# A change to a kernel

A Trainium2 kernel in raw Bass. Each change is traced through the code before it is run; then its result is given, and at the end why.

## The inputs

From the reference program:

~~~python
kernel_name = 'mk_adj_ffn_d1_adj_r2_c386f8'
~~~

The reference program's inputs, by name, type and shape:

~~~text
x: float32 [64, 128, 128]
adj: int32 [64, 128, 128]
L0_gnn_weight: float32 [3, 128, 128]
L0_gnn_w_ih: float32 [384, 128]
L0_gnn_w_hh: float32 [384, 128]
L0_gnn_b_ih: float32 [384]
L0_gnn_b_hh: float32 [384]
L0_ffn_W1: float32 [128, 512]
L0_ffn_b1: float32 [512]
L0_ffn_Wg: float32 [512, 8]
L0_ffn_bg: float32 [8]
L0_ffn_Wd: float32 [8, 512, 128]
L0_ffn_bd: float32 [8, 128]
~~~

## The kernel

This version passes the check below. Parts that the changes do not touch are left out, as marked.

~~~python
import concourse.bass as bass
from concourse import mybir
from contextlib import ExitStack
fp32 = mybir.dt.float32
f32r = mybir.dt.float32r
bf16 = mybir.dt.bfloat16
i32 = mybir.dt.int32
u32 = mybir.dt.uint32
ALU = mybir.AluOpType
ACT = mybir.ActivationFunctionType
AX = mybir.AxisListType
P = 128
GR = 4
NT = GR * P
LAYERS = 3
QUAD = 4
UNITS = QUAD * LAYERS
def build(nc, x, adj, W, w_ih, w_hh, b_ih, b_hh, W1, b1, Wg, bg, Wd, bd, out):
    GRAPHS = x.shape[0]
    GROUPS = GRAPHS // GR
    QUADS = GROUPS // QUAD
    TOK = GRAPHS * P
    HID = W1.shape[1]
    KC = HID // P
    CT = P // KC
    E = Wd.shape[0]
    EPS = 1e-5
    REGION = TOK + P
    ROW = P + 16
    MEAN, RSTD, PROB, TOKEN = P, P + 1, P + 2, P + 3
    SLOTS = (TOK + E * (P - 1)) // P
    SGROUPS = -(-SLOTS // GR)
    FINE = SGROUPS - 4
    RING = 6
    SETS = 4
    NOBODY = 1 << 20
    EARLY = 8
    ACT_ROWS = 3
    EARLY_SG = (EARLY * GR - E + 1) // GR
    EARLY_SLOTS = EARLY_SG * GR
    LATE_SLOTS = SLOTS - EARLY_SLOTS
    h_out = out.rearrange("a n c -> (a n) c")
    sorted_rows = nc.dram_tensor("sorted_rows", ((E + 1) * REGION, ROW), fp32).ap()
    SUB = 32
    QP = P // SUB
    ctx = ExitStack()
    with ctx:
        def sb(name, shape, dt=fp32):
            return ctx.enter_context(nc.sbuf_tensor(name, shape, dt))
        def sem(name):
            return ctx.enter_context(nc.semaphore(name))
        ident = sb("ident", [P, P])
        half = sb("half", [P, QUAD * GR])
        before = sb("before", [P, P], bf16)
        ones = sb("ones", [P, P], bf16)
# ... lines 56 to 72 left out
        A = sb("A", [P, QUAD, NT])
# ... lines 74 to 81 left out
        stats = sb("stats", [P, QUAD, GR, 6])
        mv = sb("mv", [P, QUAD, GR, 2])
        shift_by = sb("shift_by", [P, QUAD, GR])
        ids = sb("ids", [P, GRAPHS], i32)
        lgT = sb("lgT", [P, 2, GR, CT])
# ... lines 87 to 106 left out
        used = sb("used", [P, E + 1])
        room, shift = sb("room", [P, E]), sb("shift", [P, E])
        first_used = sb("first_used", [P, 1])
        tab = sb("tab", [P, 3])
# ... lines 111 to 115 left out
        HT = adj_f[:, 0:2 * KC * NT].rearrange("p (b k n) -> p b k n", b=2, k=KC)
# ... lines 117 to 121 left out
        bank = [ctx.enter_context(nc.psum_tensor(f"bank{i}", [P, NT], fp32)) for i in range(8)]
        pR, pZ, pGH, pGI, pAG, pT, pF, pX = bank
        WF = (pGI, pF, pX)
        LG = (pX, pAG)
        TAB = pF[0:1, P:4 * P]
# ... lines 127 to 143 left out
        band_in, hn_ok = [sem("band_in"), sem("band_in_odd")], sem("hn_ok")
        bn_ok, mv_ok, var_ok, rstd_ok, xn_ok, shift_ok = (
            sem(n) for n in ("bn_ok", "mv_ok", "var_ok", "rstd_ok", "xn_ok", "shift_ok"))
        diff_ok, zd_ok, htlo_ok = (sem(n) for n in ("diff_ok", "zd_ok", "htlo_ok"))
        g_bn, g_mv, g_rstd, g_xn, g_t, g_xhi, g_xlo, g_w1, g_h, g_lg, g_lgT = (
            sem("g_" + n) for n in ("bn", "mv", "rstd", "xn", "t", "xhi", "xlo", "w1", "h", "lg", "lgT"))
        g_dve, g_sh, g_oh, g_th, g_rk, g_prob, g_pos, g_out, g_pdve, g_place, g_base = (
            sem("g_" + n) for n in ("dve", "sh", "oh", "th", "rk", "prob", "pos", "out", "pdve", "place", "base"))
# ... lines 152 to 161 left out
        def hold(eng, s, value):
            if not isinstance(value, int) or value > 0:
                eng.wait_ge(s, value)
        def places(engine, row, sg, top):
            _, found = nc.values_load_multi_w_load_instructions(row[0:1, sg * GR:sg * GR + slots(sg)], engines=(engine,),
                                                                min_val=0, max_val=top)
            return found
        def settle(eng):
            eng.sem_inc(passed, 1)
        UN = UNITS * QUADS
        KINDS = {"all": (0, 1, 2), "first": (0,), "later": (1, 2), "inner": (0, 1), "last": (2,)}
        def layer(u):
            return (u % UNITS) // QUAD
        def exists(u):
            return 0 <= u < UN
        def first(u):
            return exists(u) and layer(u) == 0
        def made(kind, u):
            return sum(1 for v in range(u + 1) if layer(v) in KINDS[kind])
        def by_graph(o):
            return o.rearrange("p (s g e) -> p g s e", s=QP, g=GR)
        def banded(u):
            return (u // 2 + 1) * QP * 16
        def group(u):
            return (u // UNITS) * QUAD + u % QUAD
        def graph0(u):
            return group(u) * GR
        def ahead(s):
            return (3, 3, 2, 3) if s < 3 else (9, 8, 5, 2)
        STATS, SCALE, NORMAL, EDGES = range(4)
        EARLY_STATS = GROUPS - QUAD
        GATE_STATS = 3 + UNITS
        def before_gate(g):
            return GATE_STATS + (g // QUAD) * UNITS + (g % QUAD) * 2
        FIRST_STEPS = 3
        RETIRE = (6, 12)
        ACT_UNITS = 2
        FIRST_LOADS = GROUPS // 2
        FFN_WEIGHTS = UN - 9
        GATE_ROWS = UN - 7
        def landed(n, ways):
            return (n // ways + 1) * (GR * 16)
        def inside(s, n):
            return 0 <= s < n
        FFN_LOADS = 16 * (5 + KC)
        def slots(sg):
            return min(GR, SLOTS - sg * GR)
        def cols(sg):
            return slots(sg) * P
        def sent(n):
            return sum(slots(sg) for sg in range(SGROUPS) if sg % SETS == n)
# ... lines 213 to 217 left out
            def load_x(g):
                sp.dma_start(xres[:, g * GR:(g + 1) * GR, :], xv[:, g * GR:(g + 1) * GR, :]).then_inc(x_in[g % 2], 16)
            def load_adj(g):
                sp.dma_start(adj_i[:, g * GR:(g + 1) * GR, :], av[:, g * GR:(g + 1) * GR, :]).then_inc(adj_in[g % 2], 16)
# ... lines 222 to 226 left out
            def load_group(g):
                sp.wait_ge(x_in[g % 2], g // 2 * 16)
                sp.wait_ge(adj_in[g % 2], g // 2 * 16)
                load_x(g)
                load_adj(g)
            def state_banded(u):
                b = u % 2
                sp.wait_ge(h_ok, u + 1)
                hold(sp, hn_ok, u - 1)
                for q in range(QP):
                    sp.dma_start(bands[q * SUB:(q + 1) * SUB, b, :],
                                 hT[:, u % QUAD, q * P:(q + 1) * P]).then_inc(band_in[b], 16)
            def load_gate_weights(k):
                sp.dma_start(wg_sb[:, k, 0:E], Wg[k * P:(k + 1) * P, :]).then_inc(ffn_in, 16)
# ... lines 241 to 252 left out
                                 Wd.rearrange("e (k p) c -> p e k c", p=P)).then_inc(ffn_in, 16)
                if k == 2:
                    sp.dma_start(b1c[:], b1.rearrange("(k p) -> p k", p=P), allow_slow_non_contiguous=True).then_inc(ffn_in, 16)
                    sp.dma_start(bg_bc[:], bg.partition_broadcast(P)).then_inc(ffn_in, 16)
                if k == 3:
                    sp.dma_start(bd_bc[:], bd.rearrange("e c -> (e c)").partition_broadcast(P)).then_inc(ffn_in, 16)
                if inside(k, KC):
                    load_gate_weights(k)
            sp.wait_ge(c_gp, 8)
            sp.dma_start(sorted_rows[E * REGION:E * REGION + P, :], padrow[:]).then_inc(pad_ok, 16)
            def load_rows(sg):
                start = places(mybir.EngineType.SP, row_tab, sg, E * REGION)
                if sg >= RING:
                    sp.wait_ge(e_yo, (sg - RING + 1) * GR)
                for j in range(slots(sg)):
                    sp.dma_start(rows[:, sg % RING, j, :], sorted_rows[bass.ds(start[j], P), :]).then_inc(
                        e_in[sg % RING], 16)
            sp.wait_ge(tab_ok, 1)
            sp.wait_ge(g_early, EARLY * GR * 16)
            for sg in range(RING):
                load_rows(sg)
            sp.wait_ge(t_ends, 1)
            for e in range(E):
                end = sp.value_load(pad_tab[0:1, e:e + 1], min_val=e * REGION, max_val=e * REGION + TOK)
                sp.dma_start(sorted_rows[bass.ds(end, P), :], padrow[:]).then_inc(pad_ok, 16)
            for sg in range(RING, EARLY_SG):
                load_rows(sg)
            sp.wait_ge(tab_ok, 2)
            sp.wait_ge(g_late, (GROUPS - EARLY) * GR * 16)
            sp.wait_ge(pad_ok, (E + 1) * 16)
            for sg in range(EARLY_SG, SGROUPS):
                load_rows(sg)
            for n in range(SETS):
                sp.wait_ge(e_out[n], sent(n) * 16)
        @block.gpsimd
        def _(pool):
            nc.gpsimd.memset(ident[:], 0.0).then_inc(c_id, 1)
            nc.gpsimd.memset(ones[:], 1.0).then_inc(c_msk, 1)
            nc.gpsimd.memset(wg_sb[:], 0.0).then_inc(padded, 1)
            nc.gpsimd.memset(oh[:, :, GR, :], 0.0).then_inc(c_msk, 1)
            pool.wait_ge(c_id, 1)
            nc.gpsimd.affine_select(out=ident[:], in_=ident[:], compare_op=ALU.not_equal, fill=1.0, base=0,
                                    pattern=[[-1, P]], channel_multiplier=1).then_inc(c_id, 1)
            pool.wait_ge(c_msk, 2)
            nc.gpsimd.affine_select(out=before[:], in_=ones[:], compare_op=ALU.is_gt, fill=0.0, base=0,
                                    pattern=[[1, P]], channel_multiplier=-1).then_inc(c_msk, 1)
            nc.gpsimd.memset(half[:], -0.5).then_inc(c_gp, 1)
            nc.gpsimd.iota(ids[:], [[P, GRAPHS]], base=0, channel_multiplier=1).then_inc(c_gp, 1)
            nc.gpsimd.iota(iot[:], [[0, GR], [-1, E]], base=E, channel_multiplier=0).then_inc(c_gp, 1)
            nc.gpsimd.iota(ecap_i[:], [[1, E]], base=0, channel_multiplier=0).then_inc(c_gp, 1)
            nc.gpsimd.iota(tri_i[:], [[1, E], [-1, E]], base=0, channel_multiplier=0).then_inc(c_gp, 1)
            nc.gpsimd.iota(slot_i[:], [[0, 1]], base=0, channel_multiplier=1).then_inc(c_gp, 1)
            nc.gpsimd.memset(padrow[:, 0:TOKEN], 0.0).then_inc(c_gp, 1)
            nc.gpsimd.memset(padrow[:, TOKEN:ROW], float(NOBODY)).then_inc(c_gp, 1)
            pool.wait_ge(c_gp, 8)
            nc.gpsimd.memset(used[:, E:E + 1], 0.0).then_inc(t_zero, 1)
            nc.gpsimd.memset(xrow[:, :, TOKEN + 1:ROW], 0.0).then_inc(g_tok, 1)
            def old_state(u):
                g, b = u % QUAD, u % 2
                hold(pool, n_ok, made("all", u))
                nc.gpsimd.tensor_tensor(diff[:, b, :], hT[:, g, :], n_sb[:, b, :], ALU.subtract).then_inc(diff_ok, 1)
                hold(pool, diff_ok, made("all", u))
                nc.gpsimd.tensor_tensor(diff[:, b, :], z_sb[:, g, :], diff[:, b, :], ALU.mult).then_inc(zd_ok, 1)
            def residual(u):
                hold(pool, hn_ok, u + 1)
                gx = xres[:, graph0(u):graph0(u) + GR, :].rearrange("p g (i j) -> p g i j", j=QP)
                nc.gpsimd.tensor_tensor(gx, gx, hn[:, u % 2, :].rearrange("p (g j i) -> p g i j", g=GR, j=QP),
                                        ALU.add).then_inc(x1_ok, 1)
            def first_step(s):
                if s == 0:
                    row_scale(2)
                if s == 1:
                    row_scale(3)
                    old_state(0)
                if s == 2:
                    old_state(1)
                    state_low(0)
            def state_low(u):
                hold(pool, hthi_ok, made("inner", u))
                nc.gpsimd.tensor_tensor(hT_lo[:, u % QUAD, :], hT[:, u % QUAD, :], hT_hi[:, u % QUAD, :].bitcast(fp32),
                                        ALU.subtract).then_inc(htlo_ok, 1)
            def step_gnn(s):
                if exists(s - 1):
                    old_state(s - 1)
                u = s + ahead(s)[SCALE]
                if first(u):
                    row_scale(u)
                u = s - 2
                if exists(u) and layer(u) < LAYERS - 1:
                    state_low(u)
                u = s - 3
                if exists(u) and layer(u) == LAYERS - 1:
                    residual(u)
                if s in (2 * UNITS, 3 * UNITS, 4 * UNITS):
                    row_scales(s // UNITS - 2)
            def row_scale(u):
                var = mv[:, u % QUAD, :, 1]
                hold(pool, mv_ok, made("first", u))
                nc.gpsimd.tensor_scalar(var, var, EPS, None, ALU.add).then_inc(var_ok, 1)
                if u >= ACT_UNITS:
                    nc.gpsimd.tensor_scalar(shift_by[:, u % QUAD, :], mv[:, u % QUAD, :, 0], -1.0, None,
                                            ALU.mult).then_inc(shift_ok, 1)
                hold(pool, var_ok, made("first", u))
                nc.gpsimd.tensor_tensor(var, var, half[:, 0:GR], ALU.pow).then_inc(rstd_ok, 1)
                if u >= ACT_UNITS:
                    pool.wait_ge(shift_ok, 2 * (made("first", u) - ACT_UNITS) - 1)
                    pool.wait_ge(rstd_ok, made("first", u))
                    nc.gpsimd.tensor_tensor(shift_by[:, u % QUAD, :], shift_by[:, u % QUAD, :], var,
                                            ALU.mult).then_inc(shift_ok, 1)
            def row_scales(batch):
                var = xrow[:, batch * QUAD * GR:(batch + 1) * QUAD * GR, RSTD]
                pool.wait_ge(g_mv, (batch + 1) * QUAD)
                nc.gpsimd.tensor_scalar(var, var, EPS, None, ALU.add).then_inc(g_nw, 1)
                pool.wait_ge(g_nw, batch + 1)
                nc.gpsimd.tensor_tensor(var, var, half[:], ALU.pow).then_inc(g_rstd, 1)
                which = slice(batch * QUAD * GR, (batch + 1) * QUAD * GR)
                nc.gpsimd.tensor_scalar(gshift[:, which], xrow[:, which, MEAN], -1.0, None, ALU.mult).then_inc(g_shift, 1)
                pool.wait_ge(g_rstd, batch + 1)
                pool.wait_ge(g_shift, 2 * batch + 1)
                nc.gpsimd.tensor_tensor(gshift[:, which], gshift[:, which], var, ALU.mult).then_inc(g_shift, 1)
            def gate_step(s):
                g = s - 3
                if s == 5:
                    row_scales(QUADS - 1)
                if inside(g, GROUPS):
                    if g == 0:
                        pool.wait_ge(g_tok, 2)
                    pool.wait_ge(g_prob, g + 1)
                    pool.wait_ge(g_pos, g + 1)
                    settle(pool)
                    for j in range(GR):
                        nc.gpsimd.indirect_dma_start(
                            out=sorted_rows, out_offset=bass.IndirectOffsetOnAxis(ap=pos[:, g, j:j + 1], axis=0),
                            in_=xrow[:, g * GR + j, :], in_offset=None).then_inc(g_early if g < EARLY else g_late, 16)
            def step(s):
                if inside(s - 1, SGROUPS):
                    b = (s - 1) % SETS
                    pool.wait_ge(e_home, s)
                    for j in range(slots(s - 1)):
                        pool.wait_ge(e_yo, (s - 1) * GR + j + 1)
                        settle(pool)
                        nc.gpsimd.indirect_dma_start(
                            out=h_out, out_offset=bass.IndirectOffsetOnAxis(
                                ap=home[:, s - 1, j:j + 1], axis=0),
                            in_=yo[b][:, j, :], in_offset=None, bounds_check=TOK - 1, oob_is_err=False).then_inc(e_out[b], 16)
            row_scale(0)
            row_scale(1)
            for s in range(FIRST_STEPS):
                first_step(s)
            for s in range(FIRST_STEPS, UN + 3):
                step_gnn(s)
            for s in range(3, GROUPS + 3):
                gate_step(s)
            for s in range(1, SGROUPS + 1):
                step(s)
                if s in RETIRE:
                    nc.gpsimd.drain()
        @block.tensor
        def _(pe):
            def three(o, w_hi, w_lo, x_hi, x_lo, start, stop):
                nc.tensor.matmul(o, w_hi, x_hi, start=start, stop=False)
                nc.tensor.matmul(o, w_hi, x_lo, start=False, stop=False)
                return nc.tensor.matmul(o, w_lo, x_hi, start=False, stop=stop)
            def weight_turned(k, o, done):
                for j in range(3):
                    last = nc.tensor.transpose(o[:, j * P:(j + 1) * P], wraw[:, 3 * k + j, :], ident[:])
                last.then_inc(done, 1)
            def fused(l):
                nc.tensor.matmul(WF[l][:, 0:3 * P], wT[:, 3 + l, :], wT[:, 0:3, :].rearrange("p g e -> p (g e)"),
                                 start=True, stop=True).then_inc(wf_ps, 1)
            def unit_turned(u):
                hold(pe, xn_ok, made("first", u))
                hold(pe, h0_ok, made("first", u - 1))
                for j in range(GR):
                    last = nc.tensor.transpose(by_graph(pT[:])[:, j], xn[:, u % QUAD, j * P:(j + 1) * P],
                                               ident[:].rearrange("p (s e) -> p s e", s=QP))
                last.then_inc(t_ps, 1)
            def neighbours(u):
                if layer(u) == 0:
                    hold(pe, adj_ok, made("first", u))
                    rows_of = xn[:, u % QUAD, :]
                else:
                    hold(pe, hn_ok, u - QUAD + 1)
                    rows_of = hn[:, u % 2, :]
                for j in range(GR):
                    c = slice(j * P, (j + 1) * P)
                    last = nc.tensor.matmul(by_graph(pAG[:])[:, j], rows_of[:, c],
                                            A[:, u % QUAD, c].rearrange("p (s e) -> p s e", s=QP), start=True, stop=True)
                last.then_inc(ag_ps, 1)
            def rehearse(count):
                for _ in range(count):
                    nc.tensor.matmul(pAG[:], blank[:, 0:P], blank[:], start=True, stop=True)
# ... lines 445 to 462 left out
            def first_sums(s):
                hold(pe, h0hi_ok, made("first", s))
                for k, (o, freed) in enumerate(((pR, r_ok), (pZ, z_ok), (pGH, rhn_ok))):
                    hold(pe, freed, made("all", s - 1))
                    nc.tensor.matmul(o[:], whh_hi[:, k * P:(k + 1) * P], hT_hi[:, s, :], start=True, stop=False)
                for k, o in enumerate((pR, pZ, pGH)):
                    nc.tensor.matmul(o[:], whh_lo[:, k * P:(k + 1) * P], hT_hi[:, s, :], start=False, stop=False)
                hold(pe, h0lo_ok, made("first", s))
                for k, o in enumerate((pR, pZ, pGH)):
                    last = nc.tensor.matmul(o[:], whh_hi[:, k * P:(k + 1) * P], hT_lo[:, s, :], start=False, stop=(k == 2))
                last.then_inc(hh_ps, 1)
            def step_gnn(s):
# ... lines 475 to 477 left out
                elif exists(s):
                    if layer(s) == 0:
                        hold(pe, h0hi_ok, made("first", s))
                        hold(pe, h0lo_ok, made("first", s))
                    else:
                        hold(pe, hthi_ok, made("inner", s - 4))
                        hold(pe, htlo_ok, made("inner", s - 4))
                    for k, (o, freed) in enumerate(((pR, r_ok), (pZ, z_ok), (pGH, rhn_ok))):
                        hold(pe, freed, made("all", s - 1))
                        w = slice(k * P, (k + 1) * P)
                        last = three(o[:], whh_hi[:, w], whh_lo[:, w], hT_hi[:, g, :], hT_lo[:, g, :],
                                     start=True, stop=(k == 2))
# ... lines 490 to 495 left out
                if exists(s):
# ... lines 497 to 504 left out
                    for k, (o, done) in enumerate(((pR, r_ps), (pZ, z_ps), (pGI, in_ps))):
                        if k == 2:
                            hold(pe, cand_ok, made("all", s - 1))
                        w = slice(k * P, (k + 1) * P)
                        three(o[:], wf_hi[:, layer(s), w], wf_lo[:, layer(s), w], ag_hi[:, b, :], ag_lo[:, b, :],
                              start=(k == 2), stop=True).then_inc(done, 1)
                if exists(u):
                    neighbours(u)
            def turned(g):
                pe.wait_ge(g_xn_act, g + 1)
                if g >= ACT_ROWS:
                    pe.wait_ge(g_xn, g - ACT_ROWS + 1)
                hold(pe, g_xlo, g)
                for j in range(GR):
                    last = nc.tensor.transpose(pT[:, j * P:(j + 1) * P], xn[:, g % 4, j * P:(j + 1) * P], ident[:])
                last.then_inc(g_t, 1)
            HB = (pR, pZ, pGH, pGI)
            def hidden(xb, chunks, done, n=NT):
                for k in chunks:
                    w = slice(k * P, (k + 1) * P)
                    three(HB[k][:, 0:n], w1_hi[:, w], w1_lo[:, w], hT_hi[:, xb, 0:n], hT_lo[:, xb, 0:n],
                          start=True, stop=True).then_inc(done, 1)
# ... lines 527 to 584 left out
            def table(n):
                pe.wait_ge(t_made, n * 3)
                hold(pe, tab_ok, n - 1)
                for k in range(3):
                    last = nc.tensor.matmul(TAB[:, k * P:(k + 1) * P], tab[:, k:k + 1], ident[:],
                                            start=True, stop=True)
                last.then_inc(tab_ps, 1)
            def rows_ready(sg):
                pe.wait_ge(e_xhi, sg + 1)
                pe.wait_ge(e_xlo, sg + 1)
                hold(pe, e_h, sg * KC)
            def turned_rows(sg):
                pe.wait_ge(e_xn, sg * GR + slots(sg))
                for j in range(slots(sg)):
                    last = nc.tensor.transpose(pT[:, j * P:(j + 1) * P], xn[:, sg % 2, j * P:(j + 1) * P], ident[:])
                last.then_inc(e_t, 1)
            held = []
            def weights_at(sg):
                if sg == 0:
                    pe.wait_ge(tab_ok, 1)
                if sg == EARLY_SG:
                    pe.wait_ge(tab_ok, 2)
                return places(mybir.EngineType.PE, wd_tab, sg, (E - 1) * KC * P)
            def expert(sg, j, o, at):
                for k in range(KC):
                    last = nc.tensor.matmul(o, HT[:, sg % 2, k, j * P:(j + 1) * P], wd_sb[:, bass.ds(at + k * P, P)],
                                            start=(k == 0), stop=(k == KC - 1))
                return last
            def slot_alone(sg, j, at):
                n = sg * GR + j
                k = n - FINE * GR
                hold(pe, e_yb, n - 2 if k >= 3 else (0, (FINE - 1) * GR, FINE * GR)[k])
                expert(sg, j, YB[(n - FINE * GR) % 3][:, 0:P], at[j]).then_inc(e_y, 1)
            YB = (pF, pX, pAG)
            def step(s):
                if inside(s, SGROUPS):
                    rows_ready(s)
                    hidden(s % 2, (0, 1), e_w1)
                    at = weights_at(s - 1)
                    hidden(s % 2, (2, 3), e_w1)
                    if s == SGROUPS - 2:
                        held.append(weights_at(s))
                if inside(s + 1, SGROUPS):
                    turned_rows(s + 1)
                if inside(s - 1, SGROUPS):
                    o = (pX, pAG)[(s - 1) % 2]
                    if s - 1 < 2:
                        pe.wait_ge(g_lgT, GROUPS - 1 + (s - 1))
                    pe.wait_ge(e_h, s * KC)
                    if s - 1 < FINE:
                        hold(pe, e_yb, (s - 2) * GR)
                        for j in range(GR):
                            last = expert(s - 1, j, o[:, j * P:(j + 1) * P], at[j])
                        last.then_inc(e_y, GR)
                    else:
                        for j in range(GR):
                            slot_alone(s - 1, j, at)
            def last_rows():
                one, two = SGROUPS - 2, SGROUPS - 1
                at_one = held[0]
                rows_ready(two)
                slot_alone(one, 0, at_one)
                hidden(two % 2, (0,), e_w1, cols(two))
                at_two = weights_at(two)
                slot_alone(one, 1, at_one)
                hidden(two % 2, (1, 2), e_w1, cols(two))
                slot_alone(one, 2, at_one)
                hidden(two % 2, (3,), e_w1, cols(two))
                slot_alone(one, 3, at_one)
                pe.wait_ge(e_h, SGROUPS * KC)
                for j in range(slots(two)):
                    slot_alone(two, j, at_two)
            opening()
            for s in range(UN):
                step_gnn(s)
            for s in range(3):
                step_gnn(UN + s)
                gate_step(s)
            for s in range(3, GROUPS + 1):
                gate_step(s)
            step(1)
            gate_step(GROUPS + 1)
            step(2)
            table(2)
            for s in range(3, SGROUPS - 1):
                step(s)
            last_rows()
        @block.scalar
        def _(act):
            act.dma_start(wraw[:, 0:3, :], w_ih.rearrange("(g p) e -> p g e", p=P)).then_inc(ih_in, 16)
            act.dma_start(wraw[:, 6:9, :], W.rearrange("l d e -> d l e")).then_inc(wl_in, 16)
            act.dma_start(bi[:], b_ih.rearrange("(k p) -> p k", p=P), allow_slow_non_contiguous=True).then_inc(b_in, 16)
            act.dma_start(bh[:], b_hh.rearrange("(k p) -> p k", p=P), allow_slow_non_contiguous=True).then_inc(b_in, 16)
            def fused_high(l):
                act.wait_ge(wf_ps, l + 1)
                nc.scalar.activation(wf_hi[:, l, :], WF[l][:, 0:3 * P], ACT.Copy).then_inc(whi_done, 1)
            def opening():
                act.wait_ge(blank_ok, 1)
                nc.scalar.activation(wake[:], blank[:, 0:1], ACT.Sigmoid)
                act.wait_ge(ih_tr, 1)
                nc.scalar.activation(wT[:, 0:3, :].rearrange("p g e -> p (g e)"), pR[:, 0:3 * P], ACT.Copy).then_inc(wt_sb, 1)
                act.wait_ge(wl_tr, 1)
                nc.scalar.activation(wT[:, 3, :], pGH[:, 0:P], ACT.Copy).then_inc(wt_sb, 1)
                nc.scalar.activation(wT[:, 4:6, :].rearrange("p l (j i) -> p l j i", j=QP),
                                     pGH[:, P:3 * P].rearrange("p (l i j) -> p l j i", l=LAYERS - 1, j=QP),
                                     ACT.Copy).then_inc(wt_sb, 1)
                act.wait_ge(hh_tr, 1)
                nc.scalar.activation(whh_hi[:], pZ[:, 0:3 * P], ACT.Copy).then_inc(whi_done, 1)
                rows_turned_high(0)
            def new_state(u):
                hold(act, cand_ok, made("all", u))
                nc.scalar.activation(n_sb[:, u % 2, :], cand[:, u % 2, :], ACT.Tanh, bias=bi[:, 2:3]).then_inc(n_ok, 1)
            def normalise(u):
                act.wait_ge(shift_ok, 2 * (made("first", u) - ACT_UNITS))
                for j in range(GR):
                    last = nc.scalar.activation(xn[:, u % QUAD, j * P:(j + 1) * P], xres[:, graph0(u) + j, :], ACT.Identity,
                                                bias=shift_by[:, u % QUAD, j:j + 1], scale=mv[:, u % QUAD, j, 1:2])
                last.then_inc(xn_ok, 1)
            def gate_rows(g, part):
                act.wait_ge(g_shift, 2 * (g // QUAD + 1))
                for j in (2 * part, 2 * part + 1):
                    at = g * GR + j
                    last = nc.scalar.activation(xn[:, g % 4, j * P:(j + 1) * P], xres[:, at, :], ACT.Identity,
                                                bias=gshift[:, at:at + 1], scale=xrow[:, at, RSTD:PROB])
                if part == 1 or g >= ACT_ROWS:
                    last.then_inc(g_xn_act, 1)
            def rows_turned_high(u):
                hold(act, t_ps, made("first", u))
                nc.scalar.activation(hT_hi[:, u % QUAD, :], pT[:], ACT.Copy).then_inc(h0hi_ok, 1)
            def reset(u):
                hold(act, r_ps, made("all", u))
                nc.scalar.activation(r_sb[:, u % 2, :], pR[:], ACT.Sigmoid, bias=bsum[:, 0:1]).then_inc(r_ok, 1)
            def update(u):
                hold(act, z_ps, made("all", u))
                nc.scalar.activation(z_sb[:, u % QUAD, :], pZ[:], ACT.Sigmoid, bias=bsum[:, 1:2]).then_inc(z_ok, 1)
            def rows_turned(u):
                act.wait_ge(h0lo_ok, made("first", u))
                if u >= QUAD:
                    act.wait_ge(band_in[u % 2], banded(u - QUAD))
                nc.scalar.activation(hT[:, u % QUAD, :], pT[:], ACT.Copy).then_inc(h0_ok, 1)
            def neighbours_high(u):
                hold(act, ag_ps, made("all", u))
                nc.scalar.activation(ag_hi[:, u % 2, :], pAG[:], ACT.Copy).then_inc(aghi_ok, 1)
            def state_high(u):
                hold(act, h_ok, made("all", u))
                nc.scalar.activation(hT_hi[:, u % QUAD, :], hT[:, u % QUAD, :], ACT.Copy).then_inc(hthi_ok, 1)
            def first_step(s):
                u = s + 1
                neighbours_high(s)
                if s == 0:
                    fused_high(0)
                    rows_turned(0)
                if u >= ACT_UNITS:
                    normalise(u)
                rows_turned_high(u)
                if s == 0:
                    fused_high(1)
                    fused_high(2)
                    act.wait_ge(c_dv, 1)
                if s == 2:
                    new_state(1)
                reset(s)
                if s == 1:
                    new_state(0)
                    rows_turned(2)
                update(s)
                if s == 0:
                    rows_turned(1)
                if s == 2:
                    state_high(0)
                    rows_turned(3)
            def step_gnn(s):
                u = s + 1
                if exists(s):
                    neighbours_high(s)
                if exists(s - 1):
                    new_state(s - 1)
                if s >= 3 and first(s + ahead(s)[NORMAL]):
                    normalise(s + ahead(s)[NORMAL])
                if inside(s - GATE_ROWS, 2 * ACT_ROWS):
                    gate_rows((s - GATE_ROWS) // 2, (s - GATE_ROWS) % 2)
                if first(u):
                    rows_turned_high(u)
                if u == UN:
                    turned_high(0)
                if exists(s):
                    reset(s)
                    update(s)
                if first(u):
                    rows_turned(u)
                u = s - 2
                if exists(u) and layer(u) < LAYERS - 1:
                    state_high(u)
                if s == FFN_WEIGHTS:
                    act.wait_ge(ffn_in, FFN_LOADS)
                    nc.scalar.activation(w1_hi[:], w1raw[:], ACT.Copy).then_inc(w1_hi_done, 1)
            def turned_high(g):
                act.wait_ge(g_t, g + 1)
                nc.scalar.activation(hT_hi[:, g % 2, :], pT[:], ACT.Copy).then_inc(g_xhi, 1)
            def gelus(hb, s, chunks, ready, done, n=NT):
                for k in chunks:
                    hold(act, ready, s * KC + k + 1)
                    nc.scalar.activation(HT[:, hb, k, 0:n], HB[k][:, 0:n], ACT.Gelu, bias=b1c[:, k:k + 1]).then_inc(done, 1)
            HB = (pR, pZ, pGH, pGI)
            def gate_step(s):
                if s > 0 and inside(s + 1, GROUPS):
                    turned_high(s + 1)
                if s + 1 == GROUPS:
# ... lines 793 to 796 left out
                if inside(s, GROUPS):
                    hold(act, g_lg, s - 1)
                    gelus(s % 2, s, (0, 1), g_w1, g_h)
                if s == 0:
# ... lines 801 to 804 left out
                if inside(s - 2, GROUPS):
                    b = (s - 2) % 2
                    act.wait_ge(g_sh, s - 1)
                    hold(act, g_prob, s - 3)
                    nc.scalar.activation(th[:, b, :, :], sh[:, b, :, :], ACT.Tanh, scale=0.5).then_inc(g_th, 1)
                if inside(s, GROUPS):
# ... lines 811 to 813 left out
            def expert_high(sg):
                n = cols(sg)
                act.wait_ge(e_t, sg + 1)
                nc.scalar.activation(hT_hi[:, sg % 2, 0:n], pT[:, 0:n], ACT.Copy).then_inc(e_xhi, 1)
            def step(s):
                hold(act, e_y, (s - 1) * GR)
                gelus(s % 2, s, range(KC), e_w1, e_h, cols(s))
                if inside(s + 1, SGROUPS):
                    expert_high(s + 1)
# ... lines 823 to 832 left out
        def _(dve):
# ... lines 834 to 837 left out
            def row_stats(u, part):
                dve.wait_ge(x_in[group(u) % 2], (group(u) // 2 + 1) * 16)
                for j in part:
                    last = nc.vector.bn_stats(stats[:, u % QUAD, j, :], xres[:, graph0(u) + j, :])
                if part[-1] == GR - 1:
                    last.then_inc(bn_ok, 1)
            def row_moments(u):
                dve.wait_ge(bn_ok, made("first", u))
                for j in range(GR):
                    last = nc.vector.bn_aggr(mv[:, u % QUAD, j, :], stats[:, u % QUAD, j, :])
                last.then_inc(mv_ok, 1)
            def normalise(u, j):
                return stt(xn[:, u % QUAD, j * P:(j + 1) * P], xres[:, graph0(u) + j, :], mv[:, u % QUAD, j, 0:1],
                           mv[:, u % QUAD, j, 1:2].to_broadcast([P, P]), ALU.subtract, ALU.mult)
            def gate_stats(g, j):
                return nc.vector.bn_stats(gstats[:, g % 2, j, :], xres[:, g * GR + j, :])
            def gate_moments(g):
                dve.wait_ge(g_bn, g + 1)
                for j in range(GR):
                    last = nc.vector.bn_aggr(xrow[:, g * GR + j, MEAN:PROB], gstats[:, g % 2, j, :])
                last.then_inc(g_mv, 1)
            def gate_normal(g, j):
                at = g * GR + j
                return stt(xn[:, g % 4, j * P:(j + 1) * P], xres[:, at, :], xrow[:, at, MEAN:RSTD],
                           xrow[:, at, RSTD:PROB].to_broadcast([P, P]), ALU.subtract, ALU.mult)
            def turned_low(g):
                dve.wait_ge(g_xhi, g + 1)
                tt(hT_lo[:, g % 2, :], pT[:], hT_hi[:, g % 2, :].bitcast(fp32), ALU.subtract).then_inc(g_xlo, 1)
            def adjacency(u):
                dve.wait_ge(adj_in[group(u) % 2], (group(u) // 2 + 1) * 16)
                ts(A[:, u % QUAD, :].rearrange("p (g n) -> p g n", g=GR),
                   adj_i[:, graph0(u):graph0(u) + GR, :], 0, None, ALU.not_equal).then_inc(adj_ok, 1)
            def first_rows_low(u):
                dve.wait_ge(h0hi_ok, made("first", u))
                tt(hT_lo[:, u % QUAD, :], pT[:], hT_hi[:, u % QUAD, :].bitcast(fp32), ALU.subtract).then_inc(h0lo_ok, 1)
            def fused_low(l):
                dve.wait_ge(whi_done, l + 2)
                tt(wf_lo[:, l, :], WF[l][:, 0:3 * P], wf_hi[:, l, :].bitcast(fp32), ALU.subtract).then_inc(wlo_done, 1)
            def opening():
                row_stats(0, range(GR))
                row_moments(0)
                row_stats(1, range(GR))
                dve.wait_ge(rstd_ok, 1)
                normalise(0, 0)
                normalise(0, 1)
# ... lines 883 to 917 left out
            def neighbours_low(u):
                hold(dve, aghi_ok, made("all", u))
                tt(ag_lo[:, u % 2, :], pAG[:], ag_hi[:, u % 2, :].bitcast(fp32), ALU.subtract).then_inc(aglo_ok, 1)
            def reset(u):
                hold(dve, r_ok, made("all", u))
                stt(cand[:, u % 2, :], pGH[:], bh[:, 2:3], r_sb[:, u % 2, :], ALU.add, ALU.mult).then_inc(rhn_ok, 1)
            def candidate(u):
                hold(dve, in_ps, made("all", u))
                hold(dve, rhn_ok, made("all", u))
                tt(cand[:, u % 2, :], pGI[:], cand[:, u % 2, :], ALU.add).then_inc(cand_ok, 1)
            def state(u):
                hold(dve, zd_ok, made("all", u))
                tt(hT[:, u % QUAD, :], n_sb[:, u % 2, :], diff[:, u % 2, :], ALU.add).then_inc(h_ok, 1)
            def state_rows(u):
                b = u % 2
                dve.wait_ge(band_in[b], banded(u))
                if u >= 2:
                    hold(dve, ag_ps, made("all", u + QUAD - 2) if layer(u - 2) < LAYERS - 1 else 0)
                    hold(dve, x1_ok, made("last", u - 2))
                nc.vector.transpose(hn[:, b, :].rearrange("p (g j e) -> p j g e", g=GR, j=QP),
                                    bands[:, b, :].rearrange("p (j g e) -> p j g e", g=GR, j=QP)).then_inc(hn_ok, 1)
            def normal_rows(u):
                dve.wait_ge(rstd_ok, made("first", u))
                for j in range(GR):
                    last = normalise(u, j)
                last.then_inc(xn_ok, 1)
            def step_gnn(s):
# ... lines 945 to 952 left out
                if first(measured):
                    row_stats(measured, (0, 1))
                if s > 3 and first(measured - 1):
                    row_moments(measured - 1)
                between(s)
# ... lines 958 to 976 left out
            def between(s):
# ... lines 978 to 981 left out
                if w == 0:
                    nc.vector.tensor_copy(rev[:].rearrange("p g e -> p (g e)"), iot[:]).then_inc(tb, 1)
                    ts(tri[:], tri_i[:], 0.0, None, ALU.is_ge).then_inc(t_ch, 1)
                if w == 1:
                    dve.wait_ge(w1_hi_done, 1)
                    tt(w1_lo[:], w1raw[:], w1_hi[:].bitcast(fp32), ALU.subtract).then_inc(w1_lo_done, 1)
                if w == 2:
                    nc.vector.tensor_copy(slot[:], slot_i[:]).then_inc(t_ch, 1)
                    ts(ecap[:], ecap_i[:], float(REGION), None, ALU.mult).then_inc(tb, 1)
                    ts(base[:], ecap_i[:], float(REGION), None, ALU.mult).then_inc(tb, 1)
                if w == 5:
                    nc.vector.tensor_copy(xrow[:, :, TOKEN], ids[:]).then_inc(g_tok, 1)
            ROUTE, PLACE, SOFT = 3, 3, 4
            def gate_step(s):
# ... lines 996 to 1005 left out
                if route:
                    dve.wait_ge(g_lg, s - 1)
                    nc.vector.transpose(lgT[:, b, :, :].rearrange("p g c -> p (g c)"), LG[b][:, 0:P]).then_inc(g_lgT, 1)
                if route and not place:
                    dve.wait_ge(g_lgT, s - 1)
                    tt(lg, lgT[:, b, :, 0:E], bg_bc[:].unsqueeze(1).to_broadcast([P, GR, E]), ALU.add).then_inc(g_lg4, 1)
# ... lines 1012 to 1015 left out
                if place:
                    dve.wait_ge(g_rk, s - 2)
                    tt(rk[:, d, :, :], pF[:, 0:GR * E].rearrange("p (g e) -> p g e", g=GR),
                       base[:].unsqueeze(1).to_broadcast([P, GR, E]), ALU.add).then_inc(g_place, 1)
                if route and place:
                    dve.wait_ge(g_lgT, s - 1)
                    tt(lg, lgT[:, b, :, 0:E], bg_bc[:].unsqueeze(1).to_broadcast([P, GR, E]), ALU.add).then_inc(g_lg4, 1)
                if route and place:
                    dve.wait_ge(g_lg4, s - 1)
                    red(mx[:, b, :], lg, AX.X, ALU.max).then_inc(g_dve, 1)
# ... lines 1026 to 1032 left out
                if place:
                    dve.wait_ge(g_place, m + 1)
                    tt(base[:], pF[:, GR * E:(GR + 1) * E], base[:], ALU.add).then_inc(g_base, 1)
                    tt(rk[:, d, :, :], rk[:, d, :, :], oh[:, d, 0:GR, :], ALU.mult).then_inc(g_place, 1)
                if stat:
                    gate_stats(measured, 1)
                if route:
                    dve.wait_ge(g_sh, s - 1)
                    stt(mt[:, b, :, :], sh[:, b, :, :], 0.0, rev[:], ALU.is_ge, ALU.mult).then_inc(g_dve, 1)
                if place:
                    dve.wait_ge(g_place, m + 2)
# ... lines 1044 to 1068 left out
                if route:
                    dve.wait_ge(g_th, s - 1)
                    ts(den[:, b, :, :], th[:, b, :, :], -1.0, 1.0, ALU.mult, ALU.add).then_inc(g_pdve, 1)
                if norm:
                    dve.wait_ge(g_rstd, (s + 3) // QUAD + 1)
# ... lines 1074 to 1079 left out
                if route:
                    dve.wait_ge(g_pdve, k + 2)
                    stt(ex[:, b, :, :], th[:, b, :, :], 1.0, num[:, b, :, :], ALU.add, ALU.mult).then_inc(g_pdve, 1)
                if route:
                    dve.wait_ge(g_pdve, k + 3)
# ... lines 1085 to 1090 left out
            def tabled(first, count, nth):
                dve.wait_ge(tab_ps, nth)
                nc.vector.tensor_copy(tables[:, :, first:first + count],
                                      TAB.rearrange("o (k p) -> o k p", k=3)[:, :, 0:count]).then_inc(tab_ok, 1)
            def full_blocks_counted():
# ... lines 1096 to 1098 left out
                dve.wait_ge(t_ch, 4)
                ts(ni[:], ni[:], 7, None, ALU.arith_shift_right).then_inc(t_ch, 1)
                dve.wait_ge(t_ch, 5)
                nc.vector.tensor_copy(nblk[:], ni[:]).then_inc(t_ch, 1)
                dve.wait_ge(t_ch, 6)
                tt(cumt[:], tri[:], nblk[:].unsqueeze(1).to_broadcast([P, E, E]), ALU.mult).then_inc(t_ch, 1)
                ts(skip[:], nblk[:], float(-P), float(REGION), ALU.mult, ALU.add).then_inc(t_ch, 1)
                dve.wait_ge(t_ch, 8)
                red(cum[:], cumt[:], AX.X, ALU.add).then_inc(t_ch, 1)
                dve.wait_ge(t_ch, 9)
                ts(le[:], cum[:], slot[:, 0:1], None, ALU.is_le).then_inc(t_ch, 1)
                tt(room[:], nblk[:], cum[:], ALU.subtract).then_inc(t_ch, 1)
            def full_blocks_placed():
                dve.wait_ge(t_ch, 11)
                red(esum[:], le[:], AX.X, ALU.add).then_inc(t_ch, 1)
                tt(cum[:], le[:], skip[:], ALU.mult).then_inc(t_ch, 1)
                dve.wait_ge(t_ch, 13)
                red(rsum[:], cum[:], AX.X, ALU.add).then_inc(t_ch, 1)
                ts(tab[:, 1:2], esum[:], float(E - 1), float(KC * P), ALU.min, ALU.mult).then_inc(t_made, 1)
                ts(tab[:, 2:3], esum[:], float(E - 1), float(P), ALU.min, ALU.mult).then_inc(t_made, 1)
                dve.wait_ge(t_ch, 14)
                stt(rsum[:], slot[:], float(P), rsum[:], ALU.mult, ALU.add).then_inc(t_ch, 1)
                dve.wait_ge(t_ch, 15)
                ts(tab[:, 0:1], rsum[:], float(E * REGION), None, ALU.min).then_inc(t_made, 1)
                ts(room[:], room[:], float(EARLY_SLOTS), 0.0, ALU.add, ALU.max).then_inc(t_used, 1)
                dve.wait_ge(t_used, 1)
                dve.wait_ge(t_zero, 1)
                tt(used[:, 0:E], room[:], nblk[:], ALU.min).then_inc(t_used, 1)
                dve.wait_ge(t_used, 2)
                tt(shift[:], used[:, 1:E + 1], used[:, 0:E], ALU.subtract).then_inc(t_used, 1)
                ts(first_used[:], used[:, 0:1], float(P), None, ALU.mult).then_inc(t_used, 1)
                dve.wait_ge(t_used, 3)
                ts(shift[:], shift[:], float(P), None, ALU.mult).then_inc(t_used, 1)
            def rest():
                nc.vector.tensor_copy(pad_tab[:], base[0:1, :]).then_inc(t_ends, 1)
                tt(nf[:], base[:], ecap[:], ALU.subtract).then_inc(t_late, 1)
                dve.wait_ge(t_late, 1)
                ts(ni[:], nf[:], float(P - 1), None, ALU.add).then_inc(t_late, 1)
                dve.wait_ge(t_late, 2)
                ts(ni[:], ni[:], 7, None, ALU.arith_shift_right).then_inc(t_late, 1)
                dve.wait_ge(t_late, 3)
                nc.vector.tensor_copy(nf[:], ni[:]).then_inc(t_late, 1)
                dve.wait_ge(t_late, 4)
                tt(nblk[:], nf[:], used[:, 0:E], ALU.subtract).then_inc(t_late, 1)
                dve.wait_ge(t_late, 5)
                tt(cumt[:], tri[:], nblk[:].unsqueeze(1).to_broadcast([P, E, E]), ALU.mult).then_inc(t_late, 1)
                ts(skip[:], nblk[:], float(-P), float(REGION), ALU.mult, ALU.add).then_inc(t_late, 1)
                dve.wait_ge(t_late, 7)
                dve.wait_ge(t_used, 5)
                red(cum[:], cumt[:], AX.X, ALU.add).then_inc(t_late, 1)
                tt(skip[:], skip[:], shift[:], ALU.add).then_inc(t_late, 1)
                dve.wait_ge(t_late, 9)
                ts(le[:], cum[:], slot[:, 0:1], None, ALU.is_le).then_inc(t_late, 1)
                dve.wait_ge(t_late, 10)
                red(esum[:], le[:], AX.X, ALU.add).then_inc(t_late, 1)
                tt(cum[:], le[:], skip[:], ALU.mult).then_inc(t_late, 1)
                dve.wait_ge(t_late, 12)
                red(rsum[:], cum[:], AX.X, ALU.add).then_inc(t_late, 1)
                ts(tab[:, 1:2], esum[:], float(E - 1), float(KC * P), ALU.min, ALU.mult).then_inc(t_made, 1)
                ts(tab[:, 2:3], esum[:], float(E - 1), float(P), ALU.min, ALU.mult).then_inc(t_made, 1)
                dve.wait_ge(t_late, 13)
                stt(rsum[:], slot[:], float(P), rsum[:], ALU.mult, ALU.add).then_inc(t_late, 1)
                dve.wait_ge(t_late, 14)
                ts(tab[:, 0:1], rsum[:], first_used[:, 0:1], float(E * REGION), ALU.add, ALU.min).then_inc(t_made, 1)
            def split_rows(sg):
                n = cols(sg)
                dve.wait_ge(e_xhi, sg + 1)
                tt(hT_lo[:, sg % 2, 0:n], pT[:, 0:n], hT_hi[:, sg % 2, 0:n].bitcast(fp32), ALU.subtract).then_inc(e_xlo, 1)
            def rows_normal(sg):
                b, r = sg % 2, sg % RING
                dve.wait_ge(e_in[r], landed(sg, RING) - (GR - slots(sg)) * 16)
                hold(dve, e_t, sg - 1)
                for j in range(slots(sg)):
                    ts(xn[:, b, j * P:(j + 1) * P], rows[:, r, j, 0:P], rows[:, r, j, MEAN:MEAN + 1],
                       rows[:, r, j, RSTD:RSTD + 1], ALU.subtract, ALU.mult).then_inc(e_xn, 1)
            def step(s):
                fine = s - 1 >= FINE
                if inside(s + 1, SGROUPS) and not fine:
                    split_rows(s + 1)
                if inside(s + 2, SGROUPS):
                    rows_normal(s + 2)
                if inside(s - 1, SGROUPS):
# ... lines 1181 to 1190 left out
                    def product(j, sums):
                        tt(yb[:, b, j, :], sums, bd_bc[:, bass.ds(at[j], P)], ALU.add).then_inc(e_yb, 1)
                    def result(j):
                        dve.wait_ge(e_yb, (s - 1) * GR + j + 1)
                        stt(yo[y][:, j, :], yb[:, b, j, :], rows[:, r, j, PROB:PROB + 1], rows[:, r, j, 0:P],
                            ALU.mult, ALU.add).then_inc(e_yo, 1)
                    if fine:
                        for j in range(slots(s - 1)):
# ... lines 1199 to 1201 left out
                            result(j)
                            if j == 0 and inside(s + 1, SGROUPS):
                                split_rows(s + 1)
                    else:
                        dve.wait_ge(e_y, s * GR)
                        product(0, o[:, 0:P])
# ... lines 1208 to 1211 left out
            YB = (pF, pX, pAG)
# ... lines 1213 to 1237 left out
_INS = ['x', 'adj', 'L0_gnn_weight', 'L0_gnn_w_ih', 'L0_gnn_w_hh', 'L0_gnn_b_ih', 'L0_gnn_b_hh',
        'L0_ffn_W1', 'L0_ffn_b1', 'L0_ffn_Wg', 'L0_ffn_bg', 'L0_ffn_Wd', 'L0_ffn_bd']
def kernel(**inputs):
# ... lines 1241 to 1246 left out
    for name in _INS:
        a = _np.ascontiguousarray(inputs[name])
        arrays[f"in_{name}_dram"] = a
        args.append(nc.dram_tensor(f"in_{name}_dram", a.shape, _mybir.dt.from_np(a.dtype), kind="ExternalInput").ap())
    shape = inputs['x'].shape
    args.append(nc.dram_tensor("out_0_dram", shape, _mybir.dt.float32, kind="ExternalOutput").ap())
# ... lines 1253 to 1256 left out
~~~

## The check

Each version is built for the chip and then run in the instruction-level simulator with its race detector on. The run must end, and the outputs must be finite and agree with the reference within bounds. A version can fail by a data race, a semaphore race, a deadlock, NaN or inf, wrong values, a read of memory that it has not written, or a refusal by the build. The simulator fills memory that was never written with NaN and refuses most reads of bytes that still belong to an earlier tile. The race detector takes semaphore waits and drains, with what follows from them, as order. Queue order serves between TensorE's matmuls and transposes, except in the row-tile case below; on another engine it does not order a compute instruction's write after an earlier compute instruction's read, whatever the distance. It also counts as data races, when nothing orders them, two engines on one PSUM bank and 32-partition quadrant, reads included; two matmuls from different row tiles of one tiling mode into one bank and quadrant; and two Pool instructions in which different Q7 cores both read or both write the same 16 partitions, the cores being counted from each operand's start partition. A wait on an engine's compute instruction covers its earlier compute instructions. Most reads of SBUF or PSUM bytes last written under another tensor's name are refused, padding included.

## Change 1, to the kernel above

~~~diff
--- before.py
+++ after.py
@@ -335,8 +335,8 @@
                 if exists(s - 1):
                     old_state(s - 1)
                 u = s + ahead(s)[SCALE]
-                if first(u):
-                    row_scale(u)
+                if first(u) and u % 2 == 1:
+                    row_scale_pair(u)
                 u = s - 2
                 if exists(u) and layer(u) < LAYERS - 1:
                     state_low(u)
@@ -345,6 +345,18 @@
                     residual(u)
                 if s in (2 * UNITS, 3 * UNITS, 4 * UNITS):
                     row_scales(s // UNITS - 2)
+            def row_scale_pair(u):
+                units = slice(u % QUAD - 1, u % QUAD + 1)
+                var, shift = mv[:, units, :, 1], shift_by[:, units, :]
+                n = made("first", u)
+                pool.wait_ge(mv_ok, n)
+                nc.gpsimd.tensor_scalar(var, var, EPS, None, ALU.add).then_inc(var_ok, 2)
+                nc.gpsimd.tensor_scalar(shift, mv[:, units, :, 0], -1.0, None, ALU.mult).then_inc(shift_ok, 2)
+                pool.wait_ge(var_ok, n)
+                nc.gpsimd.tensor_tensor(var, var, half[:, 0:2 * GR].rearrange("p (q g) -> p q g", q=2), ALU.pow).then_inc(rstd_ok, 2)
+                pool.wait_ge(shift_ok, 2 * (n - ACT_UNITS) - 2)
+                pool.wait_ge(rstd_ok, n)
+                nc.gpsimd.tensor_tensor(shift, shift, var, ALU.mult).then_inc(shift_ok, 2)
             def row_scale(u):
                 var = mv[:, u % QUAD, :, 1]
                 hold(pool, mv_ok, made("first", u))
@@ -695,7 +707,7 @@
                 hold(act, cand_ok, made("all", u))
                 nc.scalar.activation(n_sb[:, u % 2, :], cand[:, u % 2, :], ACT.Tanh, bias=bi[:, 2:3]).then_inc(n_ok, 1)
             def normalise(u):
-                act.wait_ge(shift_ok, 2 * (made("first", u) - ACT_UNITS))
+                act.wait_ge(shift_ok, 2 * (made("first", u if u < QUAD else u | 1) - ACT_UNITS))
                 for j in range(GR):
                     last = nc.scalar.activation(xn[:, u % QUAD, j * P:(j + 1) * P], xres[:, graph0(u) + j, :], ACT.Identity,
                                                 bias=shift_by[:, u % QUAD, j:j + 1], scale=mv[:, u % QUAD, j, 1:2])
~~~

### Trace

1. The diff, in order.
 - Hunk 1, Pool `step_gnn`: `row_scale(u)` on every first-layer unit becomes `row_scale_pair(u)` on odd first-layer units.
 - Hunk 2: new `row_scale_pair`. It touches `mv[:, units, :, 0/1]`, `shift_by[:, units, :]` and `half[:, 0:8]`, waits on `mv_ok`, `var_ok`, `shift_ok` and `rstd_ok`, and raises the last three by 2 at a time.
 - Hunk 3, ACT `normalise`: the `shift_ok` target uses `u | 1` for `u >= QUAD`.

2. Sizes. `row_scales` runs at s = 24, 36, 48 for batches 0 to 2 and at gate step 5 for `QUADS - 1`. That fits QUADS = 4, GROUPS = 16, UN = 48. First-layer units are 0-3, 12-15, 24-27 and 36-39.

3. Which units reach the pair? Units 0 and 1 are scaled by the direct calls, and 2 and 3 by `first_step`, all still through `row_scale`. `step_gnn` starts at s = 3 with `ahead(s)[SCALE]` = 8, so u starts at 11. Unit 12 is skipped at s = 4 and u = 13 runs at s = 5. Unit 14 is skipped at s = 6 and u = 15 runs at s = 7. Later pairs are 25 (s = 17), 27 (s = 19), 37 (s = 29) and 39 (s = 31). No first-layer unit is lost, since each even one has its odd partner in the same block of four.

4. Slots. u = 13 gives `slice(0, 2)`, which is units 12 and 13. u = 15 gives `slice(2, 4)`, units 14 and 15. u = 39 gives `slice(2, 4)`, units 38 and 39. No slice starts below 0 or ends above 4.

5. Shapes. `mv` is [P, 4, 4, 2], so `var` is [P, 2, 4] with steps 8 and 2. `shift` is [P, 2, 4] with steps 4 and 1. `half` is [P, 16], and columns 0:8 viewed with q=2 give [P, 2, 4]. The shapes match. All operands are fp32 in SBUF with dim 0 over the partitions, so no PSUM operand reaches Pool. `half` is filled wholly by a Pool memset that raises `c_gp`, and `pool.wait_ge(c_gp, 8)` precedes every use.

6. Pool semaphore counts. Before s = 5, `var_ok` = 4, `rstd_ok` = 4 and `shift_ok` = 4 (two each from units 2 and 3). For u = 13, n = 6.
 - `var_ok` goes 4 to 6 and the wait is 6.
 - `shift_ok` goes 4 to 6 on the negation; the wait is 2*(6-2)-2 = 6.
 - `rstd_ok` goes 4 to 6 and the wait is 6.
 - The final product lifts `shift_ok` to 8.
 For u = 15, n = 8: `var_ok` 8, `shift_ok` 10 against a wait of 2*6-2 = 10, then 12. For u = 39, n = 16: `shift_ok` enters at 24, reaches 26 against a wait of 26, and ends at 28. Each target needs exactly the intended instruction.

7. Could an increment of 2 be refused or count wrongly? The kernel already raises a compute semaphore by more than 1 with `last.then_inc(e_y, GR)`. Only Pool raises the three semaphores here, and its increments lie in a single chain with waits between dependent stages, so no wait can be met by a different increment.

8. Is the input of both units ready? `pool.wait_ge(mv_ok, 6)` needs `row_moments(13)`, each `row_moments` raising `mv_ok` once. DVE runs `row_moments(measured - 1)`; the line fixing `measured` is left out, but progress for unit 13 was already required by the old `row_scale(13)` at the same Pool step. A wait on unit 13's moments covers unit 12's earlier ones on DVE. The aggregates for units 12 and 13 are both visible.

9. Hazards inside Pool. The add on `var` is read by `pow` only after `var_ok` 6. The negation reads lane 0 of `mv`, while add and pow write lane 1, so the bytes are disjoint. The product reads the negated mean after `shift_ok` 6 and the power after `rstd_ok` 6. The Trainium skill's GPSIMD page warns that consecutive Pool instructions do not order the cores against each other; here each core keeps its own partitions, and waits stand between dependent instructions anyway. No write follows an unguarded read.

10. ACT waits. `normalise(s + 5)` runs unit 12 at s = 7, 13 at s = 8, 14 at s = 9 and 15 at s = 10. The new targets are 12|1 = 13, giving 2*(6-2) = 8; 13 gives 8; 14|1 = 15 gives 2*(8-2) = 12; 15 gives 12. Those are the values after the final product. An unchanged target for unit 12 would be 6, the negation alone; the hunk closes that. Units 2 and 3 keep 2 and 4, matching `row_scale`. Since the product waits for `rstd_ok`, the `scale=mv[...]` read is ordered too.

11. Can later work overwrite what ACT still reads? Pair 25 writes `shift_by` slots 0:2 at Pool s = 17. Their last readers are ACT `normalise(12)` and `normalise(13)` at s = 7 and 8. Pool has by then waited in `old_state(16)` on `n_ok` 17, an ACT instruction issued after them, which covers both. Pair 15 at s = 7 overwrites slots 2:4, read by `normalise(2)` and `normalise(3)` in the opening steps; `old_state(6)` waits `n_ok` 7, issued later by ACT. For pair 13, units 0 and 1 never used `shift_by`; their `mv` readers are DVE normalises, which precede DVE's own `row_moments(13)` that Pool waits on.

12. DVE rewriting `mv`: `row_moments(24)` comes about eleven steps after pair 13 read the slot. DVE `state` meanwhile waits on `zd_ok`, raised by Pool after the pair, and DVE `reset` on ACT through `r_ok`. While pair 13 runs, DVE may aggregate unit 14 into slot 2, outside 0:2; pair 15 waits for units 14 and 15.

13. Does losing the `mv_ok` wait at s = 4 and 6 strip an order from neighbours? `old_state` writes `diff`, read earlier by DVE `state(u - 2)`. Its guard is `n_ok`, which follows `cand_ok` from DVE. Steps 8 to 15 have no row scaling at all and run the same `old_state`/`state_low` body, so their order rests on these per-unit waits. `residual` starts only at layer 2 and waits on `hn_ok`. The exact DVE placement is among the left-out lines; the printed chain does not lean on `mv_ok`.

14. Could the later scaling of unit 12 deadlock? ACT needs it at s = 7. Pool supplies it at s = 5 after `old_state(4)`, needing ACT `new_state(4)` from ACT step 5. Unit 14 is needed at ACT s = 9 and supplied at Pool s = 7, which needs ACT step 7. Unit 13 keeps its old timing. All dependencies point backwards. DVE's `normal_rows` target on `rstd_ok` for early units is unchanged.

15. Weighing. The values are the same elementwise operations on the same data, and no cycle, race or bad index appeared. The riskiest new access is ACT's read of unit 12's `shift_by`, whose negated-only state could be taken; the raised target 8 from `u | 1` closes it. The forecast is that the version passes.

Verdict before the run: it passes the check (chance of passing: 95 in 100).

### Result

The version passed the check. It also gave the right result on a Trainium2 chip.

## Why change 1 passed

A near version failed with a data race:

~~~text
RaceCondition: Single-core race (core 0)
READ(shift_by) without proper synchronization with prior op WRITE(shift_by) which is Pool instruction #50, but this READ is only synchronized with Pool instructions through #48.
Prior Instruction I-1637 :  PL TensorTensor out=[dt.float32@shift_by_set:[[16, 128], [1, 8]]] in=[dt.float32@shift_by_set:[[16, 128], [1, 8]], dt.float32@mv_set+1:[[32, 128], [2, 8]]] op=AluOpType.mult  update:S[shift_ok]+=2
[cut]
~~~

From that version to this one:

~~~diff
--- before.py
+++ after.py
@@ -708,5 +708,5 @@
                 nc.scalar.activation(n_sb[:, u % 2, :], cand[:, u % 2, :], ACT.Tanh, bias=bi[:, 2:3]).then_inc(n_ok, 1)
             def normalise(u):
-                act.wait_ge(shift_ok, 2 * (made("first", u) - ACT_UNITS))
+                act.wait_ge(shift_ok, 2 * (made("first", u if u < QUAD else u | 1) - ACT_UNITS))
                 for j in range(GR):
                     last = nc.scalar.activation(xn[:, u % QUAD, j * P:(j + 1) * P], xres[:, graph0(u) + j, :], ACT.Identity,
~~~

The weak point is ACT's read of `shift_by` for the even unit of each pair. In `row_scale_pair(13)` `shift_ok` enters at 4, the negation raises it to 6, and the final `ALU.mult` into `shift` raises it to 8. For unit 12 the near version's `2 * (made("first", u) - ACT_UNITS)` is 2*(5-2) = 6, which the negation alone meets, so ACT may read before the product. `u if u < QUAD else u | 1` makes it 2*(6-2) = 8. Unit 14 moves likewise from 10 to 12, while units 2 and 3, still scaled singly, keep 2 and 4.

The near run shows this. The unordered write is a Pool TensorTensor, `op=AluOpType.mult`, eight elements of `shift_by`, `update:S[shift_ok]+=2`, instruction #50, and the read is ordered only through #48. In the pair, two instructions before the product stands the negation. The printed part does not name the reader; likely it is `normalise(12)`, since the write starts at slot 0.

The rule comes from code and message: a wait orders a read only after the increments its value requires. The product itself waits for `rstd_ok`, so the raised target also orders ACT's `scale` read from `mv`.

The trace in hindsight. The forecast was right, and step 10 decided it: it gave 6 as the unchanged target for unit 12, "the negation alone", which is the near version's failure, and 8 as the new one. Step 6's counts recompute: 4, 6, 8 for unit 13, 8, 10, 12 for unit 15, and 24, 26, 28 for unit 39. Steps 8, 12 and 13 lean on DVE order whose lines are partly left out, the value of `measured` among them. The pass settles those doubts for the check, including the dropped `mv_ok` waits of step 13, and step 7's question about increments of 2.

To carry over. When per-unit producer instructions are merged into one that raises a semaphore for several units, recompute each consumer's wait for every unit of the group and check that an intermediate stage's larger increment cannot meet it.
